# A change to a kernel

A Trainium2 kernel in raw Bass. Each change is traced through the code before it is run; then its result is given, and at the end why.

## The inputs

From the reference program:

~~~python
kernel_name = 'mk_seq_preln_d4_jaxref_r8_07a5ff'
~~~

The reference program's inputs, by name, type and shape:

~~~text
L0_attn_x: float32 [16, 256, 128]
L0_attn_Wqkv: float32 [384, 128]
L0_attn_Wproj: float32 [128, 128]
L0_attn_bproj: float32 [128]
L0_ffn_w_gate: int32 [384, 128]
L0_ffn_w_up: int32 [384, 128]
L0_ffn_w_down: int32 [128, 384]
L1_attn_Wqkv: float32 [128, 384]
L1_attn_bqkv: float32 [384]
L1_attn_Wout: float32 [128, 128]
L1_attn_bout: float32 [128]
L1_ffn_router_w: float32 [16, 128]
L1_ffn_correction_bias: float32 [16]
L1_ffn_gate_w: float32 [16, 128, 32]
L1_ffn_up_w: float32 [16, 128, 32]
L1_ffn_down_w: float32 [16, 32, 128]
L1_ffn_shared_gate_w: float32 [256, 128]
L1_ffn_shared_up_w: float32 [256, 128]
L1_ffn_shared_down_w: float32 [128, 256]
L2_attn_in_proj_w: float32 [128, 128]
L2_attn_conv_w: float32 [128, 1, 4]
L2_attn_conv_b: float32 [128]
L2_attn_W_q: float32 [128, 128]
L2_attn_W_k: float32 [128, 128]
L2_attn_W_v: float32 [128, 128]
L2_attn_W_alpha: float32 [128, 128]
L2_attn_b_alpha: float32 [128]
L2_attn_W_beta: float32 [128, 128]
L2_attn_b_beta: float32 [128]
L2_attn_out_proj_w: float32 [128, 128]
L2_ffn_W1: float32 [512, 128]
L2_ffn_b1: float32 [512]
L2_ffn_W2: float32 [128, 512]
L2_ffn_b2: float32 [128]
L3_attn_Wr: float32 [128, 2]
L3_attn_br: float32 [2]
L3_attn_step_bias: float32 [3]
L3_attn_ln1_g: float32 [128]
L3_attn_ln1_b: float32 [128]
L3_attn_ln2_g: float32 [128]
L3_attn_ln2_b: float32 [128]
L3_attn_ls1: float32 [128]
L3_attn_ls2: float32 [128]
L3_attn_Wqkv: float32 [128, 384]
L3_attn_Wout: float32 [128, 128]
L3_attn_Wgate: float32 [128, 128]
L3_attn_Win_ssm: float32 [128, 256]
L3_attn_conv_w: float32 [128, 1, 4]
L3_attn_conv_b: float32 [128]
L3_attn_Wout_ssm: float32 [128, 128]
L3_attn_Wg: float32 [128, 8]
L3_attn_W1: float32 [8, 128, 256]
L3_attn_W2: float32 [8, 256, 128]
L3_attn_W3: float32 [8, 128, 256]
L3_ffn_router_kernel_DE: float32 [128, 8]
L3_ffn_kernel_gating_EDF: float32 [8, 128, 256]
L3_ffn_kernel_up_EDF: float32 [8, 128, 256]
L3_ffn_kernel_down_EFD: float32 [8, 256, 128]
~~~

## The kernel

This version passes the check below. Parts that the changes do not touch are left out, as marked.

~~~python
from contextlib import ExitStack
import numpy as np
import concourse.bass as bass
from concourse import mybir
F32 = mybir.dt.float32
F32R = mybir.dt.float32r
BF16 = mybir.dt.bfloat16
I32 = mybir.dt.int32
ALU = mybir.AluOpType
ACT = mybir.ActivationFunctionType
AX = mybir.AxisListType
P = 128
BATCH, T, C = 16, 256, 128
TILES = BATCH * T // P
BLK = 512
NBLK = BATCH * T // BLK
H, HD = 16, 8
LN_EPS = 1e-5
BIG = 1e30
# ... lines 20 to 31 stand in the diff
    "const": [("ident", 128), ("low", 128), ("upinc", 128), ("gt", 128), ("lvl", 7 * 128), ("bd8", 128), ("bd64", 128),
              ("isl", 2), ("code16", 16), ("code4", 4), ("sel16", 512)],
    "maskc": [("i100", 128), ("mnat", 512)],
}
INTS = 3 * 384
PRIMED = ("kept", "logits_ready", "logits_read", "five_read")
class Signal:
    def __init__(self, sem, per, base):
        self.sem, self.per, self.base = sem, per, base
    def at(self, it, k=None):
        return self.base + it * self.per + (self.per if k is None else k)
# ... lines 43 to 53 left out
class Kernel:
    def __init__(self, nc, ctx, dram):
        self.nc, self.ctx, self.dram = nc, ctx, dram
        self.nsem = 0
        self.events = {}
        self.phases = []
        self.ps = ctx.enter_context(nc.psum_tensor("ps", [P, 8, 512], F32))
        self.X = self.sb("X", [P, TILES, C])
# ... lines 62 to 70 stand in the diff
        at = 4096
        for name in ("l0", "l1a", "l1f"):
            self.alloc_pack(name, self.region[:, at:at + width[name]])
            at += width[name]
# ... lines 75 to 77 left out
        self.alloc_pack("l3m", self.scr2[:, 0:width["l3m"]])
        self.alloc_pack("l3f", self.region[:, 4096:4096 + width["l3f"]])
        self.mpack = self.sb("w_mask", [P, 640], BF16)
        self.neghalf = self.sb("neghalf", [P, 64])
        self.stats = self.sb("stats", [P, 4, 6])
        self.mv = self.sb("mv", [P, 4, 2])
        self.vare = self.sb("vare", [P, 4])
        self.rstd = self.sb("rstd", [P, 4])
        self.xn = self.sb("xn", [P, 4, C])
        self.logits = self.sb("logits", [P, TILES, 16])
        self.combine = self.sb("combine", [P, TILES, 16])
# ... lines 89 to 92 left out
        self.ready = {n: self.sem("weights_ready_" + n) for n in ("l1a", "l3a")}
        self.phase_end = self.sem("phase_end")
    def sb(self, name, shape, dt=F32):
        return self.ctx.enter_context(self.nc.sbuf_tensor(name, shape, dt))
# ... lines 97 to 99 left out
    def signals(self, blocks, **per):
        found = {}
        for name, n in per.items():
            if name not in self.events:
                self.events[name] = [self.sem(name), 1 if name in PRIMED else 0]
            sem, base = self.events[name]
            found[name] = Signal(sem, n, base)
# ... lines 107 to 109 left out
        at, views = 0, {}
# ... lines 111 to 115 left out
    def carve(self, *shapes, base=None):
        out, at = [], 0
        base = self.scr if base is None else base
        for s in shapes:
            n = int(np.prod(s))
            v = base[:, at:at + n]
            if len(s) == 2:
                v = v.rearrange("p (a b) -> p a b", b=s[1])
            elif len(s) == 3:
                v = v.rearrange("p (a b c) -> p a b c", b=s[1], c=s[2])
            elif len(s) == 4:
# ... lines 127 to 132 stand in the diff
        pool.tensor_tensor(self.neghalf[:, 62:63], self.neghalf[:, 60:61], self.neghalf[:, 61:62], ALU.add)
        pool.drain()
    def add_phase(self, **engines):
        self.phases.append(engines)
# ... lines 137 to 143 left out
def bc(ap, shape):
    return ap.broadcast_to(shape)
class Norm:
    def __init__(self, k, tiles, bank, router=None, tail_t=None, scale=None, shift=None, src=None):
        self.k, self.J, self.bank, self.router, self.tail_t = k, tiles, bank, router, tail_t
        self.scale, self.shift, self.src = scale, shift, src
# ... lines 150 to 176 left out
    def pool(self, pool, it):
# ... lines 178 to 183 left out
        if self.router is not None:
            pool.wait_ge(self.e["xt_ready"].sem, self.e["xt_ready"].at(it))
            k.step(pool)
            pool.tensor_copy(k.XT[:, bass.ts(it, self.J * P)], self.tail_t).then_inc(self.e["kept"].sem, 1)
# ... lines 188 to 205 left out
    def act(self, act, it):
# ... lines 207 to 217 left out
        if self.scale is None:
            act.activation(dst, src, ACT.Copy).then_inc(self.e["xt_ready"].sem, 1)
        else:
            act.activation(dst, src, ACT.Identity, bias=self.shift, scale=self.scale).then_inc(self.e["xt_ready"].sem, 1)
# ... lines 222 to 228 left out
def phase_setup(k):
    nc = k.nc
    ln = Norm(k, 4, 0)
    def sp(sp):
        for name in ("const", "l0"):
            sp.dma_start(k.wload[name], k.dram[name]).then_inc(k.arrive[name], 16)
        sp.dma_start(k.X[:, :, :], k.dram["x"]).then_inc(k.arrive["x"], 16)
# ... lines 236 to 259 left out
    k.add_phase(sp=sp, pool=pool, dve=dve, act=act, pe=pe)
def phase_linear_attention(k):
    nc, ps, w, cst = k.nc, k.ps, k.w["l0"], k.w["const"]
    e = k.signals(NBLK, xs_ready=1, q_ready=1, kv_ready=1, neg_ready=2, exp_ready=2, phi_ready=1, v_ready=1,
# ... lines 264 to 270 stand in the diff
        return ap.rearrange("p (b t) c -> p b t c", b=2)
    def pool(pool):
        pool.memset(vb[:, :, 128:129], 1.0)
        def body(it):
# ... lines 275 to 277 left out
            pool.tensor_copy(xs, k.XT[:, bass.ts(it, BLK)]).then_inc(e["xs_ready"].sem, 1)
            ln.pool(pool, it)
        over(pool, NBLK, body)
    def pe(pe):
        pe.wait_ge(k.arrive["l0"], 16)
        def body(it, late):
            if begun(it):
                pe.wait_ge(e["phi_ready"].sem, e["phi_ready"].at(it - 1))
            pe.matmul(ps[:, 0, :], w["wq"], k.XT[:, bass.ts(it, BLK)], start=True, stop=True).then_inc(e["q_ready"].sem, 1)
# ... lines 287 to 307 left out
            if begun(it):
                pe.wait_ge(e["proj_read"].sem, e["proj_read"].at(it - 1))
            for j in range(4):
                ins = pe.matmul(ps[:, 6, j * P:(j + 1) * P], oT[:, j * P:(j + 1) * P], w["wproj"], start=True, stop=True)
            ins.then_inc(e["proj_ready"].sem, 1)
        over_late(pe, NBLK, body, lambda it: ln.pe(pe, it))
    def act(act):
        def body(it, late):
# ... lines 316 to 323 left out
            act.activation(vb[:, :, 0:128].rearrange("p (b t) c -> p b t c", b=2), kpart(128),
                           ACT.Copy).then_inc(e["v_ready"].sem, 1)
        over_late(act, NBLK, body, lambda it: ln.act(act, it))
    def dve(dve):
        dve.wait_ge(k.arrive["l0"], 16)
        def body(it):
# ... lines 330 to 352 left out
            if begun(it):
                dve.wait_ge(e["proj_ready"].sem, e["proj_ready"].at(it - 1))
            dve.tensor_tensor(oT, ps[:, 4, :], rden, ALU.mult).then_inc(e["norm_ready"].sem, 1)
            dve.wait_ge(e["proj_ready"].sem, e["proj_ready"].at(it))
            dve.tensor_tensor(tmp, ps[:, 6, :].rearrange("p (j c) -> p j c", c=P),
                              w["bproj"].rearrange("p (a c) -> p a c", a=1).broadcast_to([P, 4, P]),
                              ALU.add).then_inc(e["proj_read"].sem, 1)
# ... lines 360 to 366 left out
def phase_ffn(k, w, chunks, per_y, func=ACT.Silu, b1=None, comb_t=None, routed=0, comb=None, finish=None, ln=None,
              pre=None, store=None):
    nc, ps = k.nc, k.ps
# ... lines 370 to 374 left out
    sil, hT, acc, hu, tmp = k.carve((2, 512), (2, 512), (4, 128), (512,), (4, 128))
    gate, up, down = w
    def pe(pe):
        if pre:
            pre(pe)
        def gu(it, c):
# ... lines 381 to 397 left out
            if c < routed:
                pe.matmul(ps[:, 6, :], k.w["const"]["sel16"][0:16, c * P:(c + 1) * P],
                          comb_t[0:16, bass.ts(it, BLK)], start=True, stop=True).then_inc(e["spread"].sem, 1)
# ... lines 401 to 423 left out
        def late(it):
            if ln:
                ln.pe(pe, it)
                if ln.router is not None:
                    ln.pe_route(pe, it)
# ... lines 429 to 452 left out
        def late(it):
            if ln:
                ln.act(act, it)
                if ln.router is not None:
                    ln.act_route(act, it)
        over_late(act, NBLK, body, late)
    def dve(dve):
        def body(it):
# ... lines 461 to 471 left out
            for c in range(chunks):
                if gated:
# ... lines 474 to 480 left out
                    if c < routed:
                        dve.tensor_tensor(hu, ps[:, s, :], sil[:, c % 2, :], ALU.mult)
                        dve.drain()
                        dve.wait_ge(e["spread"].sem, e["spread"].at(it, c + 1))
# ... lines 485 to 525 left out
def spread_last(ap, m):
    return ap.rearrange("p (n a) -> p n a", a=1).broadcast_to([P, ap.shape[1], m])
def phase_route_groups(k, comb_t):
    nc, ps, cst, w = k.nc, k.ps, k.w["const"], k.w["l1f"]
    e = k.signals(1, bounded=1, score_exp=1, combined=1)
    t = k.signals(NBLK, staged=1, comb_turned=1, comb_kept=1)
    expn, score, sb, eq, picked, sel, top, gs, g1, g2, geq, stage = k.carve(
        (32, 16), (32, 16), (32, 16), (32, 16), (32, 16), (32, 16), (256,), (32, 4), (32, 4), (32, 4), (32, 4), (4, 16))
    def act(act):
        act.wait_ge(e["bounded"].sem, e["bounded"].at(0))
        act.activation(expn, expn, ACT.Exp, scale=-1.0).then_inc(e["score_exp"].sem, 1)
        def body(it):
            act.wait_ge(t["comb_turned"].sem, t["comb_turned"].at(it))
            act.activation(comb_t[0:16, bass.ts(it, BLK)], ps[0:16, 0, :], ACT.Copy).then_inc(t["comb_kept"].sem, 1)
# ... lines 540 to 550 left out
    def pool(pool):
        pool.wait_ge(e["combined"].sem, e["combined"].at(0))
        def body(it):
# ... lines 554 to 556 left out
            pool.tensor_copy(stage, k.combine[:, bass.ts(it, 4), :]).then_inc(t["staged"].sem, 1)
        over(pool, NBLK, body)
    def dve(dve):
        dve.wait_ge(k.arrive["l1f"], 16)
# ... lines 561 to 601 left out
def phase_route_two(k, renormalise):
    cst = k.w["const"]
# ... lines 604 to 614 left out
    def dve(dve):
        dve.tensor_reduce(top[:, 0:TILES], k.logits[:, :, 0:8], AX.X, ALU.max)
        dve.drain()
        dve.tensor_tensor(v, k.logits[:, :, 0:8], spread_last(top[:, 0:TILES], 8),
                          ALU.subtract).then_inc(e["shifted"].sem, 1)
# ... lines 620 to 631 left out
        if soft:
            dve.tensor_reduce(pair[:, 1, :], v, AX.X, ALU.max)
            dve.drain()
            dve.tensor_tensor(pair[:, 0, :], pair[:, 1, :], pair[:, 0, :], ALU.subtract).then_inc(s["gap_ready"].sem, 1)
# ... lines 636 to 648 left out
        else:
# ... lines 650 to 653 left out
            dve.tensor_reduce(top[:, 0:TILES], sel, AX.X, ALU.add)
# ... lines 655 to 657 left out
            dve.reciprocal(top[:, TILES:2 * TILES], top[:, 0:TILES])
            dve.drain()
            dve.tensor_tensor(k.combine[:, :, 0:8], sel, spread_last(top[:, TILES:2 * TILES], 8), ALU.mult)
    k.add_phase(act=act, dve=dve)
def over_staged(eng, n, body, late, stages):
    body(0, lambda stage: None)
    with eng.Fori(1, n) as it:
        body(it, lambda stage: late(it - 1, stage))
    for stage in range(stages):
        late(n - 1, stage)
# ... lines 668 to 681 stand in the diff
        return ps[:, n // 2, (n % 2) * 256:(n % 2) * 256 + 256]
# ... lines 683 to 688 stand in the diff
            pool.drain()
            pool.tensor_scalar(bm[:, 0:4], w["bq"], cst["isl"][:, 0:1], None, ALU.mult)
            pool.tensor_scalar(bm[:, 4:8], w["bk"], cst["isl"][:, 1:2], None, ALU.mult)
        else:
            pool.memset(bm, 0.0)
        pool.drain().then_inc(k.ready[name], 1)
        def body(it, late):
            if begun(it):
                pool.wait_ge(e["proj_in"].sem, e["proj_in"].at(it - 1))
            k.step(pool)
            pool.tensor_copy(xs, k.XT[:, bass.ts(it, 256)]).then_inc(e["xs_ready"].sem, 1)
            late(0)
        over_staged(pool, BATCH, body, lambda it, stage: ln.pool(pool, it), 1)
    def pe(pe):
        pe.wait_ge(k.ready[name], 1)
        pe.wait_ge(k.arrive["mask"], 16)
        pe.wait_ge(k.arrive["l1f"], 16)
        def scores(it, u):
            g, b = u // 2, 2 * (u % 2)
            for qt in range(2):
                for a in range(2):
                    r = slice(64 * (u % 2) + 32 * a, 64 * (u % 2) + 32 * a + 32)
                    ins = pe.matmul(ps[:, b + a, qt * 256:(qt + 1) * 256], qa[r, g, qt * P:(qt + 1) * P], ka[r, g, :],
                                    start=True, stop=not causal)
                if causal:
                    for a in range(2):
                        ins = pe.matmul(ps[:, b + a, qt * 256:(qt + 1) * 256], i100, mnat[:, qt * 256:(qt + 1) * 256],
                                        start=False, stop=True)
            ins.then_inc(e["nat_ready"].sem, 1)
        def turn(it, h):
            u, a = h // 2, h % 2
            if h >= 2:
                pe.wait_ge(e["low_ready"].sem, e["low_ready"].at(it, h - 1))
            for kt in range(2):
                for qt in range(2):
                    at = kt * 256 + qt * P
                    ins = pe.transpose(ps[:, 4 + a, at:at + P], Pn[:, u % 2, a, qt * 256 + kt * P:qt * 256 + (kt + 1) * P],
# ... lines 726 to 740 stand in the diff
            if begun(it):
                pe.wait_ge(e["prob_ready"].sem, e["prob_ready"].at(it - 1, 7))
            for n in range(8):
                if n == 4 and begun(it):
                    pe.wait_ge(e["prob_ready"].sem, e["prob_ready"].at(it - 1))
                wn = (w["wq"] if n % 2 == 0 else w["wk"])[:, (n // 2) * P:(n // 2 + 1) * P]
                ins = pe.matmul(proj(n), wn, x, start=True, stop=True)
                if n % 2:
                    ins.then_inc(e["proj_in"].sem, 1)
            late(0)
            pe.wait_ge(e["xs_ready"].sem, e["xs_ready"].at(it))
            for t in range(2):
                ins = pe.matmul(values_ps[:, t * P:(t + 1) * P], xs[:, t * P:(t + 1) * P], w["wv"], start=True,
                                stop=not biased)
                if biased:
# ... lines 756 to 766 stand in the diff
                    scores(it, u + 2)
                if u == 0:
                    pe.wait_ge(e["split_ready"].sem, e["split_ready"].at(it))
                for h in (2 * u, 2 * u + 1):
# ... lines 771 to 797 stand in the diff
                ln.pe(pe, it)
            if stage == 4:
                ln.pe_route(pe, it)
        over_staged(pe, BATCH, body, late, 5)
    def act(act):
        act.wait_ge(k.ready[name], 1)
        def exponentials(it, h):
# ... lines 805 to 807 left out
            if u >= 2:
                act.wait_ge(e["prob_turned"].sem, e["prob_turned"].at(it, h - 3))
            for qt in range(2):
                ins = act.activation(Pn[:, u % 2, a, qt * 256:(qt + 1) * 256],
                                     ps[:, 2 * (u % 2) + a, qt * 256:(qt + 1) * 256], ACT.Exp,
                                     bias=nf[:, u % 2, qt, a:a + 1], accum_out=sums[:, qt, h:h + 1])
            if a == 1:
                ins.then_inc(e["prob_ready"].sem, 1)
        def body(it, late):
            for n in range(8):
                if n % 2 == 0:
                    act.wait_ge(e["proj_in"].sem, e["proj_in"].at(it, n // 2 + 1))
                    if n >= 4:
                        act.wait_ge(e["split_ready"].sem, e["split_ready"].at(it, n // 2 - 1))
                side = 4 * (n % 2) + n // 2
                act.activation(th[:, n % 4, :], proj(n), ACT.Identity, bias=bm[:, side:side + 1],
                               scale=cst["isl"][:, n % 2:n % 2 + 1]).then_inc(e["half_ready"].sem, 1)
# ... lines 825 to 832 stand in the diff
            exponentials(it, 1)
# ... lines 834 to 845 stand in the diff
                if h == 15:
# ... lines 847 to 854 stand in the diff
                ln.act_route(act, it)
        over_staged(act, BATCH, body, late, 3)
    def dve(dve):
        dve.wait_ge(k.ready[name], 1)
        def maxima(it, u):
            dve.wait_ge(e["nat_ready"].sem, e["nat_ready"].at(it, u + 1))
            b = 2 * (u % 2)
            dve.tensor_reduce(nf[:, u % 2].rearrange("p q a -> p a q"),
                              ps[:, b:b + 2, :].rearrange("p a (q s) -> p a q s", q=2), AX.X, ALU.max,
                              negate=True).then_inc(e["max_ready"].sem, 1)
        def body(it, late):
            late(0)
            for n in range(8):
                dve.wait_ge(e["half_ready"].sem, e["half_ready"].at(it, (n | 1) + 1))
                dst = (ka if n % 2 else qa)[:, n // 2, :]
                b = zero[:, 0:1] if not biased else (w["bk"] if n % 2 else w["bq"])[:, n // 2:n // 2 + 1]
                ins = dve.scalar_tensor_tensor(dst, proj(n), b, th[:, n % 4, :].bitcast(F32), ALU.add, ALU.subtract)
# ... lines 872 to 879 stand in the diff
            for u in range(8):
                if u < 6:
# ... lines 882 to 888 stand in the diff
                if u == 4:
                    late(3)
# ... lines 891 to 903 stand in the diff
                ln.stats(dve, it)
            if stage == 3:
                ln.normalise(dve, it)
        over_staged(dve, BATCH, body, late, 4)
    k.add_phase(pool=pool, pe=pe, act=act, dve=dve)
def conv_taps(dve, c, x, cw, cb):
    dve.tensor_scalar(c, x, cw[:, 3:4], cb, ALU.mult, ALU.add)
    for n in range(1, 4):
        dve.drain()
        dve.scalar_tensor_tensor(c[:, :, n:T], x[:, :, 0:T - n], cw[:, 3 - n:4 - n], c[:, :, n:T], ALU.mult, ALU.add)
# ... lines 914 to 916 left out
def phase_delta_inputs(k, qkv, alpha, beta):
    nc, ps, w = k.nc, k.ps, k.w["l2a"]
    e = k.signals(NBLK, xp_ready=1, conv_ready=1, conv_gate=1, xc_ready=1, five_ready=1, gates_ready=1,
                  gates_kept=1, squares=1, norms_ready=1, inverse_norms=1, five_read=1)
    c, sg, xc, gz, sq, n2, rn, ab = k.carve(
# ... lines 922 to 945 left out
        def late(it):
            act.wait_ge(e["five_ready"].sem, e["five_ready"].at(it))
            act.activation(sq, ps[:, 1:5, 0:256], ACT.Square).then_inc(e["squares"].sem, 1)
            act.wait_ge(e["gates_ready"].sem, e["gates_ready"].at(it))
            act.activation(gz, gz, ACT.Sigmoid).then_inc(e["gates_kept"].sem, 1)
# ... lines 951 to 961 left out
            conv_taps(dve, two(c), two(ps[:, 0, :]), w["cw"], w["cb"])
# ... lines 963 to 967 left out
        def late(it):
            dve.wait_ge(e["five_ready"].sem, e["five_ready"].at(it))
            dve.tensor_tensor(gz[:, 1], tiles4(ps[:, 5, :]), row4(w["bb"]), ALU.add)
            dve.wait_ge(e["squares"].sem, e["squares"].at(it))
            dve.tensor_tensor(gz[:, 0], ps[:, 1:5, 384:512], row4(w["ba"]), ALU.add).then_inc(e["gates_ready"].sem, 1)
            dve.tensor_reduce(n2.rearrange("p a b -> p (a b)"), sq.rearrange("p a (b d) -> p (a b) d", d=64), AX.X, ALU.add)
            dve.drain()
            dve.tensor_scalar(n2, n2, 1e-24, None, ALU.max).then_inc(e["norms_ready"].sem, 1)
            dve.wait_ge(e["gates_kept"].sem, e["gates_kept"].at(it))
            dve.tensor_reduce(ab, gz.rearrange("p a j (h d) -> p (a j h) d", d=64), AX.X, ALU.add)
            dve.drain()
            dve.tensor_scalar(alpha[:, bass.ts(it, 4), :], ab[:, 0:8].rearrange("p (j h) -> p j h", h=2), 1.0 / 64, None,
                              ALU.mult)
            dve.tensor_scalar(beta[:, bass.ts(it, 4), :], ab[:, 8:16].rearrange("p (j h) -> p j h", h=2), 1.0 / 64, None,
                              ALU.mult)
            dve.tensor_scalar(ab[:, 8:16], ab[:, 8:16], 1.0 / 64, None, ALU.mult)
            dve.drain()
            dve.wait_ge(e["inverse_norms"].sem, e["inverse_norms"].at(it))
            for j in range(4):
                t = it * 4 + j
                dve.tensor_tensor(qkv[:, t, 0:256].rearrange("p (b d) -> p b d", d=64),
                                  ps[:, 1 + j, 0:256].rearrange("p (b d) -> p b d", d=64), spread_last(rn[:, j, :], 64),
                                  ALU.mult)
                ins = dve.tensor_tensor(qkv[:, t, 256:384].rearrange("p (b d) -> p b d", d=64),
                                        ps[:, 1 + j, 256:384].rearrange("p (b d) -> p b d", d=64),
                                        spread_last(ab[:, 8 + 2 * j:10 + 2 * j], 64), ALU.mult)
            ins.then_inc(e["five_read"].sem, 1)
            dve.drain()
        over_late(dve, NBLK, body, late)
    k.add_phase(pe=pe, act=act, pool=pool, dve=dve)
def phase_decays(k, alpha, la, gam):
    ps, cst = k.ps, k.w["const"]
# ... lines 1000 to 1007 left out
    def pe(pe):
# ... lines 1009 to 1011 left out
        pe.matmul(ps[:, 0, 64:128], cst["gt"], flat, start=True, stop=True).then_inc(e["log_sums"].sem, 1)
    k.add_phase(dve=dve, act=act, pe=pe)
def phase_delta_rule(k, qkv, beta, la, gam):
    nc, ps, cst, w = k.nc, k.ps, k.w["const"], k.w["l2a"]
# ... lines 1016 to 1024 left out
    at = [0]
# ... lines 1026 to 1036 left out
    U, S, R, QS, O, oT, tmp = more(4, 128), more(2, 128), more(2, 128), more(2, 128), more(4, 128), more(512,), more(4, 128)
    bv, wk = nat[:, :, 3, :], None
# ... lines 1039 to 1044 left out
    def pool(pool):
        def body(it):
# ... lines 1047 to 1067 left out
            pool.tensor_tensor(ratio, ratio, row4(cst["upinc"], 8), ALU.mult).then_inc(e["ratio_ready"].sem, 1)
            ln.pool(pool, it)
        over(pool, NBLK, body)
    def pe(pe):
        def body(it, late):
            pe.wait_ge(e["copied"].sem, e["copied"].at(it))
            if begun(it):
                pe.wait_ge(e["proj_read"].sem, e["proj_read"].at(it - 1))
# ... lines 1076 to 1144 left out
            pe.wait_ge(e["oT_kept"].sem, e["oT_kept"].at(it))
            for t in range(4):
                ins = pe.matmul(ps[:, 6, t * P:(t + 1) * P], oT[:, t * P:(t + 1) * P], w["wout"], start=True, stop=True)
            ins.then_inc(e["proj_ready"].sem, 1)
        over_late(pe, NBLK, body, lambda it: ln.pe(pe, it))
    def act(act):
        def body(it, late):
            act.wait_ge(e["qk_turned"].sem, e["qk_turned"].at(it))
            act.activation(kqT.rearrange("p t n c -> p t (n c)"), ps[:, 0:4, 0:384], ACT.Copy).then_inc(e["qk_kept"].sem, 1)
# ... lines 1154 to 1160 left out
            act.activation(U.rearrange("p (b c) d -> p c b d", c=2)[:, 0], tiles4(ps[:, 0, 0:256]),
                           ACT.Copy).then_inc(e["u0_kept"].sem, 1)
            act.wait_ge(e["u1_ready"].sem, e["u1_ready"].at(it))
            act.activation(U.rearrange("p (b c) d -> p c b d", c=2)[:, 1], tiles4(ps[:, 3, 0:256]),
                           ACT.Copy).then_inc(e["u1_kept"].sem, 1)
            act.wait_ge(e["o_turned"].sem, e["o_turned"].at(it))
            act.activation(oT, ps[:, 5, :], ACT.Copy).then_inc(e["oT_kept"].sem, 1)
        over_late(act, NBLK, body, lambda it: ln.act(act, it))
    def dve(dve):
        def body(it):
# ... lines 1171 to 1192 left out
                        dve.tensor_tensor(Xm[:, us, :], row4(cst["ident"]), T1[:, us, :], ALU.subtract)
                        ins = dve.tensor_tensor(XTm[:, us, :], row4(cst["ident"]), tiles4(ps[:, 3 * hf + 2, :]), ALU.subtract)
# ... lines 1195 to 1201 left out
            dve.tensor_tensor(S, tiles4(ps[:, 1, 0:256]), row4(cst["bd64"], 2), ALU.mult).then_inc(e["s_kept"].sem, 1)
# ... lines 1203 to 1210 left out
            dve.tensor_tensor(R, bv.rearrange("p (b c) d -> p c b d", c=2)[:, 1], R, ALU.subtract).then_inc(e["rhs_ready"].sem, 1)
# ... lines 1212 to 1217 left out
            dve.wait_ge(e["proj_ready"].sem, e["proj_ready"].at(it))
            xb = k.X[:, bass.ts(it, 4), :]
            dve.tensor_tensor(xb, xb, tiles4(ps[:, 6, :]), ALU.add)
            dve.drain().then_inc(e["proj_read"].sem, 1)
# ... lines 1222 to 1224 left out
def phase_ternary(k, names):
    ps, cst, w = k.ps, k.w["const"], k.w["l2f"]
# ... lines 1227 to 1256 left out
def phase_mix_inputs(k, xp, ssm, gate, wsum, rest):
    nc, ps, w, cst = k.nc, k.ps, k.w["l3a"], k.w["const"]
    e = k.signals(NBLK, xs_ready=1, xz_ready=1, nat_in=1, z_gate=1, g_gate=1, r_biased=1, r_kept=1,
                  conv_ready=1, conv_gate=1, ssm_in=1, ssm_out=1, ssm_read=1, gg_used=1)
    xs, c, sg, zg, u, gg, r, al, hl, tm = k.carve(
        (512,), (512,), (512,), (512,), (512,), (4, 128), (4, 4), (4, 1), (3, 4), (4, 4))
    def pool(pool):
        def body(it):
# ... lines 1265 to 1267 left out
            pool.tensor_copy(xs, k.XT[:, bass.ts(it, BLK)]).then_inc(e["xs_ready"].sem, 1)
# ... lines 1269 to 1283 left out
        def late(it):
            pe.wait_ge(e["ssm_in"].sem, e["ssm_in"].at(it))
            for j in range(4):
                ins = pe.matmul(ps[:, 4, j * P:(j + 1) * P], u[:, j * P:(j + 1) * P], w["wssm"], start=True, stop=True)
            ins.then_inc(e["ssm_out"].sem, 1)
# ... lines 1289 to 1305 left out
            conv_taps(dve, two(c), two(ps[:, 0, :]), w["cw"], w["cb"])
# ... lines 1307 to 1311 left out
            dve.tensor_tensor(r[:, :, 1:4], tm[:, :, 1:2].broadcast_to([P, 4, 3]), row4(w["sb"]), ALU.add)
# ... lines 1313 to 1338 left out
        def late(it):
            dve.wait_ge(e["ssm_out"].sem, e["ssm_out"].at(it))
            for j in range(4):
                ins = dve.tensor_scalar(ssm[:, it * 4 + j, :], ps[:, 4, j * P:(j + 1) * P],
                                        rest[:, bass.ds(it * 4 + j, 1)], None, ALU.mult)
            ins.then_inc(e["ssm_read"].sem, 1)
        over_late(dve, NBLK, body, late)
    k.add_phase(pe=pe, act=act, pool=pool, dve=dve)
def eight_layers(nc, dram):
    with ExitStack() as ctx:
        k = Kernel(nc, ctx, dram)
        region = lambda at, n: k.region[:, at:at + n * TILES].rearrange("p (t c) -> p t c", t=TILES)
        X = k.X
        phase_setup(k)
        phase_linear_attention(k)
        def add_y(bias=None):
            def finish(dve, it, acc, tmp, e):
                y = tiles4(k.ps[:, 4, :])
                xb = X[:, bass.ts(it, 4), :]
                if bias is None:
                    dve.tensor_tensor(xb, xb, y, ALU.add)
                else:
                    dve.tensor_tensor(tmp, y, row4(bias), ALU.add)
                    dve.drain()
                    dve.tensor_tensor(xb, xb, tmp, ALU.add)
# ... lines 1364 to 1366 left out
        phase_ffn(k, (w[:, 0:384], w[:, 384:768], w[:, 768:1152]), 3, 3, finish=add_y(), ln=Norm(k, 4, 7))
        def add_attention(dve, it, y, tmp, e):
            dve.tensor_tensor(tmp, y, row4(k.w["l1a"]["bout"], 2), ALU.add).then_inc(e["proj_read"].sem, 1)
            dve.drain()
# ... lines 1371 to 1379 stand in the diff
        phase_ffn(k, (w["gate"], w["up"], w["down"]), 6, 6, routed=4, comb_t=comb_t, finish=add_y(), ln=Norm(k, 4, 7))
        qkv = region(0, 384)
        heads = lambda at: k.small[:, at:at + 64].rearrange("p (t h) -> p t h", h=2)
# ... lines 1383 to 1397 left out
        def blend(dve, it, y, tmp, e):
            tl = bass.ts(it, 2)
            dve.tensor_tensor(tmp, y, gate[:, tl, :], ALU.mult).then_inc(e["proj_read"].sem, 1)
            dve.drain()
            dve.tensor_tensor(tmp, tmp, ssm[:, tl, :], ALU.add)
            dve.drain()
            dve.tensor_tensor(tmp, tmp, row4(w["ls1"], 2), ALU.mult)
            dve.drain()
# ... lines 1406 to 1412 stand in the diff
            dve.tensor_tensor(acc, acc, row4(w["ls2"]), ALU.mult)
            dve.drain()
            dve.tensor_tensor(acc, acc, xp[:, bass.ts(it, 4), :], ALU.add)
            dve.drain()
            for j in range(4):
                dve.scalar_tensor_tensor(X[:, it * 4 + j, :], acc[:, j, :], k.small[:, bass.ds(320 + it * 4 + j, 1)],
                                         X[:, it * 4 + j, :], ALU.mult, ALU.add)
# ... lines 1420 to 1427 left out
        tail4 = k.scr2[:, 8192:8704]
# ... lines 1429 to 1436 left out
        def store(e):
            def sp(sp):
                def body(it):
                    sp.wait_ge(e["rows_done"].sem, e["rows_done"].at(it))
                    sp.dma_start(dram["out"][:, bass.ts(it, 4), :], X[:, bass.ts(it, 4), :]).then_inc(k.stored, 16)
# ... lines 1442 to 1499 left out
def rows(a):
    return np.broadcast_to(np.asarray(a).reshape(1, -1), (P, np.asarray(a).size))
def chunked(w):
    n = w.shape[0] // P
    return w.reshape(n, P, w.shape[1]).transpose(1, 0, 2).reshape(P, -1)
def heads_four(w):
    m = w.reshape(w.shape[0], 4, 4, 1, HD)
# ... lines 1507 to 1512 stand in the diff
    c = {"ident": i == j, "low": i >= j, "upinc": i <= j, "gt": i > j}
    c["lvl"] = np.concatenate([(i // (2 * n) == j // (2 * n)) & (i % (2 * n) >= n) & (j % (2 * n) < n)
                               for n in (1, 2, 4, 8, 16, 32, 64)], 1)
    c["bd8"] = i // 8 == j // 8
    c["bd64"] = i // 64 == j // 64
    c["isl"] = np.stack([(np.arange(P) % 32) // 8 >= 2, ((np.arange(P) % 32) // 8) % 2 == 1], 1)
    c["code16"] = rows(16 - np.arange(16))
    c["code4"] = rows(4 - np.arange(4))
    e = np.arange(P)[:, None]
    c["sel16"] = (e < 16) & (e == np.arange(512)[None, :] // 32)
    out = np.concatenate([np.asarray(c[n], f) for n, _ in PACK["const"]], 1)
    q, s = np.arange(P)[:, None], np.arange(T)[None, :]
    m = [np.where(i == j, 100.0, 0.0)]
    m += [np.where(s > q + P * t, -100.0, 0.0) for t in range(2)]
    return out, np.concatenate(m, 1).astype(np.float32)
def layout(x):
    a = {n: np.asarray(v) for n, v in x.items()}
    g = lambda n: a[n]
    w = {}
    qkv = g("L0_attn_Wqkv").T
# ... lines 1533 to 1539 stand in the diff
                    gate=np.concatenate([flat(g("L1_ffn_gate_w")), g("L1_ffn_shared_gate_w").T], 1),
                    up=np.concatenate([flat(g("L1_ffn_up_w")), g("L1_ffn_shared_up_w").T], 1),
                    down=np.concatenate([chunked(g("L1_ffn_down_w").reshape(512, P)),
                                         chunked(g("L1_ffn_shared_down_w").T)], 1))
    w["l2a"] = dict(win=g("L2_attn_in_proj_w").T, cw=g("L2_attn_conv_w").reshape(P, 4),
                    cb=g("L2_attn_conv_b").reshape(P, 1),
                    w5=np.concatenate([g("L2_attn_W_" + n).T for n in ("q", "k", "v", "alpha", "beta")], 1),
                    ba=rows(g("L2_attn_b_alpha")), bb=rows(g("L2_attn_b_beta")), wout=g("L2_attn_out_proj_w").T)
    w["l2f"] = dict(w1=g("L2_ffn_W1").T, w2=chunked(g("L2_ffn_W2").T), b1=g("L2_ffn_b1").reshape(4, P).T,
                    b2=rows(g("L2_ffn_b2")))
    n = "L3_attn_"
    qkv = g(n + "Wqkv")
    w["l3a"] = dict(wr=g(n + "Wr"), br=rows(g(n + "br")), sb=rows(g(n + "step_bias")),
                    g1=g(n + "ln1_g").reshape(P, 1), be1=g(n + "ln1_b").reshape(P, 1),
# ... lines 1554 to 1560 stand in the diff
    w["l3f"] = dict(router=g("L3_ffn_router_kernel_DE"), gate=flat(g("L3_ffn_kernel_gating_EDF")),
                    up=flat(g("L3_ffn_kernel_up_EDF")), down=chunked(g("L3_ffn_kernel_down_EFD").reshape(2048, P)))
    out = {name: np.ascontiguousarray(np.concatenate([d[n] for n, _ in PACK[name]], 1)) for name, d in w.items()}
    out["wint"] = np.ascontiguousarray(np.concatenate([g("L0_ffn_w_gate").T, g("L0_ffn_w_up").T,
                                                       chunked(g("L0_ffn_w_down").T)], 1))
    out["x"] = np.ascontiguousarray(g("L0_attn_x").reshape(TILES, P, C).transpose(1, 0, 2))
    out["const"], out["mask"] = constants()
    return out
def kernel(**inputs):
# ... lines 1570 to 1577 left out
    dram["out"] = nc.dram_tensor("out", (P, TILES, C), F32, kind="ExternalOutput").ap()
# ... lines 1579 to 1582 left out
~~~

## The check

Each version is built for the chip and then run in the instruction-level simulator with its race detector on. The run must end, and the outputs must be finite and agree with the reference within bounds. A version can fail by a data race, a semaphore race, a deadlock, NaN or inf, wrong values, a read of memory that it has not written, or a refusal by the build. The simulator fills memory that was never written with NaN and refuses most reads of bytes that still belong to an earlier tile.

## Change 1, to the kernel above

~~~diff
--- before.py
+++ after.py
@@ -20,12 +20,12 @@
 EXP_MIN = -85.0
 PACK = {
     "l0": [("wq", 128), ("wkv", 256), ("wproj", 128), ("bproj", 128)],
-    "l1a": [("wq", 512), ("wk", 512), ("wv", 128), ("wout", 128), ("bq", 4), ("bk", 4), ("bv", 128), ("bout", 128)],
+    "l1a": [("wq", 512), ("wk", 512), ("wv", 128), ("wout", 256), ("bq", 4), ("bk", 4), ("bv", 128), ("bout", 128)],
     "l1f": [("router", 16), ("bias", 16), ("gate", 768), ("up", 768), ("down", 768)],
     "l2a": [("win", 128), ("cw", 4), ("cb", 1), ("w5", 640), ("ba", 128), ("bb", 128), ("wout", 128)],
     "l2f": [("w1", 512), ("w2", 512), ("b1", 4), ("b2", 128)],
     "l3a": [("wr", 2), ("br", 2), ("sb", 3), ("g1", 1), ("be1", 1), ("g2", 1), ("be2", 1), ("ls1", 128), ("ls2", 128),
-            ("wq", 512), ("wk", 512), ("wv", 128), ("wout", 128), ("wgate", 128), ("win", 256), ("cw", 4), ("cb", 1),
+            ("wq", 512), ("wk", 512), ("wv", 128), ("wout", 256), ("wgate", 128), ("win", 256), ("cw", 4), ("cb", 1),
             ("wssm", 128), ("wg", 8)],
     "l3m": [("gate", 2048), ("up", 2048), ("down", 2048)],
     "l3f": [("router", 8), ("gate", 2048), ("up", 2048), ("down", 2048)],
@@ -62,9 +62,9 @@
         self.XT = self.sb("XT", [P, TILES * P])
         self.w, self.wload = {}, {}
         self.region = self.sb("region", [P, TILES * 384])
-        self.scr = self.sb("scr", [P, 5888])
+        self.scr = self.sb("scr", [P, 4992])
         self.scr2 = self.sb("scr2", [P, 9728])
-        self.scr_r = self.sb("scr_r", [P, 7680], F32R)
+        self.scr_r = self.sb("scr_r", [P, 8704], F32R)
         width = {n: sum(c for _, c in PACK[n]) for n in PACK}
         for name in ("const", "l2a", "l2f", "l3a"):
             self.alloc_pack(name, self.sb("w_" + name, [P, width[name]])[:, :])
@@ -127,6 +127,7 @@
                 v = v.rearrange("p (a b c d) -> p a b c d", b=s[1], c=s[2], d=s[3])
             out.append(v)
             at += n
+        print('CARVE', at)
         assert at <= base.shape[1], (at, base.shape)
         return out
     def step(self, pool):
@@ -264,7 +265,8 @@
                   prod_ready=1, bd_ready=1, out_ready=1, norm_ready=1, proj_ready=1, proj_read=1)
     ln = Norm(k, 4, 7)
     xs, qneg, kneg, phq, phk, vb, bd, ksb, rden, oT, tmp = k.carve(
-        (512,), (512,), (4, 128), (512,), (4, 128), (4, 129), (2, 128), (2, 128), (512,), (512,), (4, 128))
+        (512,), (512,), (4, 128), (512,), (4, 128), (4, 129), (2, 128), (2, 128), (512,), (512,), (4, 128),
+        base=k.scr2)
     def kpart(lo):
         return ps[:, 1:3, :].rearrange("p b (t c) -> p b t c", c=256)[:, :, :, lo:lo + 128]
     def four(ap):
@@ -668,14 +670,16 @@
 def phase_attention(k, name, w, biased, causal, finish, ln):
     nc, ps, cst = k.nc, k.ps, k.w["const"]
     e = k.signals(BATCH, xs_ready=1, proj_in=5, half_ready=9, split_ready=5, nat_ready=8, max_ready=8, prob_ready=8,
-                  prob_turned=16, high_ready=16, low_ready=16, av_done=16, rden_ready=1, heads_ready=1, heads_turned=1,
-                  oT_kept=1, proj_ready=1, proj_read=1)
-    xs, O, both, rden, sums, oT, nf, bm, tmp, zero = k.carve(
-        (256,), (2, 128), (2 * H, HD), (2 * H,), (2, H), (256,), (2, 2, 2), (8,), (2, 128), (8,),
-        base=k.scr)
+                  prob_turned=16, high_ready=16, low_ready=16, av_done=16, rden_ready=1, rden_turned=1, rden_kept=1,
+                  heads_ready=1, proj_ready=1, proj_read=1)
+    xs, oT, rden, spread, rT, sums, nf, bm, tmp, zero = k.carve(
+        (256,), (512,), (2 * H,), (2 * H, 2 * HD), (512,), (2, H), (2, 2, 2), (8,), (2, 128), (8,), base=k.scr)
     Pn, = k.carve((2, 2, 512), base=k.scr2[:, 6144:8192])
-    qa, ka, th, V, Pt = k.carve((4, 256), (4, 256), (4, 256), (2, H, 2 * HD), (2, 2, 1024), base=k.scr_r)
-    Pt = Pt.rearrange("p b s (a c) -> p b s a c", a=2)
+    qa, ka, V, slots = k.carve((4, 256), (4, 256), (2, 2, 8 * 144), (2, 2, 512), base=k.scr_r)
+    Pt = [slots[:, n] for n in range(2)]
+    th = Pt[0].rearrange("p s (a c) -> p (s a) c", a=2)
+    vh = V.rearrange("p t g (i c) -> p t g i c", c=144)
+    vsrc = ps[:, 5, 0:256].rearrange("p (t g i d) -> p t g i d", t=2, g=2, d=HD)
     i100, mnat = k.mpack[:, 0:128], k.mpack[:, 128:640]
     values_ps = ps[:, 5, 0:256]
     def proj(n):
@@ -683,6 +687,7 @@
     def pool(pool):
         pool.wait_ge(k.arrive[name], 16)
         pool.memset(zero, 0.0)
+        pool.memset(V.bitcast(F32), 0.0)
         pool.tensor_scalar(w["wq"], w["wq"], float(HD) ** -0.5, None, ALU.mult)
         if biased:
             pool.tensor_scalar(w["bq"], w["bq"], float(HD) ** -0.5, None, ALU.mult)
@@ -726,15 +731,13 @@
                                        cst["ident"])
             ins.then_inc(e["prob_turned"].sem, 1)
         def values(it, h):
-            u, a = h // 2, h % 2
             pe.wait_ge(e["low_ready"].sem, e["low_ready"].at(it, h + 1))
-            for qt in range(2):
+            g, i = h // 8, h % 8
+            for kt in range(2):
                 for s in range(2):
-                    for kt in range(2):
-                        at = kt * 256 + qt * P
-                        ins = pe.matmul(ps[:, 6, (qt * H + h) * 16:(qt * H + h + 1) * 16],
-                                        Pt[:, u % 2, s, a, at:at + P], V[:, kt, h, :],
-                                        start=(s == 0 and kt == 0), stop=(s == 1 and kt == 1))
+                    ins = pe.matmul(ps[:, 6, g * 256:(g + 1) * 256], V[:, kt, g, P * i:P * (i + 1)],
+                                    Pt[h % 2][:, s, kt * 256:(kt + 1) * 256],
+                                    start=(i == 0 and kt == 0 and s == 0), stop=(i == 7 and kt == 1 and s == 1))
             ins.then_inc(e["av_done"].sem, 1)
         def body(it, late):
             x = k.XT[:, bass.ts(it, 256)]
@@ -756,11 +759,11 @@
                     ins = pe.matmul(values_ps[:, t * P:(t + 1) * P], cst["upinc"][0:1, :], w["bv"][0:1, :], start=False,
                                     stop=True)
             ins.then_inc(e["proj_in"].sem, 1)
+            late(1)
             pe.wait_ge(e["split_ready"].sem, e["split_ready"].at(it, 2))
             scores(it, 0)
             pe.wait_ge(e["split_ready"].sem, e["split_ready"].at(it, 4))
             scores(it, 1)
-            late(1)
             for u in range(8):
                 pe.wait_ge(e["prob_ready"].sem, e["prob_ready"].at(it, u + 1))
                 if u < 6:
@@ -771,27 +774,31 @@
                     turn(it, h)
                     if u:
                         values(it, h - 2)
-                if u == 1:
+                if u == 0:
                     late(2)
-                if u == 4:
+                if u == 5:
                     late(3)
                 if u == 6:
                     late(4)
+            values(it, 14)
         def late(it, stage):
             if stage == 0:
-                values(it, 14)
                 values(it, 15)
             if stage == 1:
                 pe.wait_ge(ln.e["logits_read"].sem, ln.e["logits_read"].at(it - 1))
+                pe.wait_ge(e["rden_ready"].sem, e["rden_ready"].at(it))
+                for g in range(2):
+                    for t in range(2):
+                        ins = pe.transpose(ps[:, 7, g * 256 + t * P:g * 256 + (t + 1) * P],
+                                           spread[:, t * H + 8 * g:t * H + 8 * g + 8, :].rearrange("p a b -> p (a b)"),
+                                           cst["ident"])
+                ins.then_inc(e["rden_turned"].sem, 1)
+            if stage == 2:
                 pe.wait_ge(e["heads_ready"].sem, e["heads_ready"].at(it))
                 for t in range(2):
-                    ins = pe.transpose(ps[:, 7, t * P:(t + 1) * P], O[:, t, :], cst["ident"])
-                ins.then_inc(e["heads_turned"].sem, 1)
-            if stage == 2:
-                pe.wait_ge(e["oT_kept"].sem, e["oT_kept"].at(it))
-                for t in range(2):
-                    ins = pe.matmul(ps[:, 7, 256 + t * P:256 + (t + 1) * P], oT[:, t * P:(t + 1) * P], w["wout"],
-                                    start=True, stop=True)
+                    for g in range(2):
+                        ins = pe.matmul(ps[:, 7, 256 + t * P:256 + (t + 1) * P], oT[:, g * 256 + t * P:g * 256 + (t + 1) * P],
+                                        w["wout"][:, g * P:(g + 1) * P], start=(g == 0), stop=(g == 1))
                 ins.then_inc(e["proj_ready"].sem, 1)
             if stage == 3:
                 pe.wait_ge(e["proj_read"].sem, e["proj_read"].at(it))
@@ -825,8 +832,10 @@
             act.wait_ge(e["proj_in"].sem, e["proj_in"].at(it))
             if begun(it):
                 act.wait_ge(e["av_done"].sem, e["av_done"].at(it - 1))
-            act.activation(V[:, :, :, 0:HD], values_ps.rearrange("p (t h d) -> p t h d", t=2, d=HD),
-                           ACT.Copy).then_inc(e["half_ready"].sem, 1)
+            for t in range(2):
+                ins = act.activation(vh[:, t, :, :, 0:HD], vsrc[:, t], ACT.Copy)
+            ins.then_inc(e["half_ready"].sem, 1)
+            late(0)
             if begun(it):
                 act.wait_ge(e["rden_ready"].sem, e["rden_ready"].at(it - 1))
             exponentials(it, 0)
@@ -834,12 +843,10 @@
             for h in range(H):
                 if h < H - 2:
                     exponentials(it, h + 2)
-                if h == 1:
-                    late(0)
                 act.wait_ge(e["prob_turned"].sem, e["prob_turned"].at(it, h + 1))
-                if h >= 4:
-                    act.wait_ge(e["av_done"].sem, e["av_done"].at(it, h - 3))
-                act.activation(Pt[:, h // 2 % 2, 0, h % 2, :], ps[:, 4 + h % 2, :], ACT.Copy).then_inc(
+                if h >= 2:
+                    act.wait_ge(e["av_done"].sem, e["av_done"].at(it, h - 1))
+                act.activation(Pt[h % 2][:, 0, :], ps[:, 4 + h % 2, :], ACT.Copy).then_inc(
                     e["high_ready"].sem, 1)
                 if h == 11:
                     late(1)
@@ -847,8 +854,8 @@
                     late(2)
         def late(it, stage):
             if stage == 0:
-                act.wait_ge(e["heads_turned"].sem, e["heads_turned"].at(it))
-                act.activation(oT, ps[:, 7, 0:256], ACT.Copy).then_inc(e["oT_kept"].sem, 1)
+                act.wait_ge(e["rden_turned"].sem, e["rden_turned"].at(it))
+                act.activation(rT, ps[:, 7, :], ACT.Copy).then_inc(e["rden_kept"].sem, 1)
             if stage == 1:
                 ln.act(act, it)
             if stage == 2:
@@ -872,8 +879,10 @@
                 if n % 2:
                     ins.then_inc(e["split_ready"].sem, 1)
             dve.wait_ge(e["half_ready"].sem, e["half_ready"].at(it))
-            dve.tensor_tensor(V[:, :, :, HD:2 * HD], values_ps.rearrange("p (t h d) -> p t h d", t=2, d=HD),
-                              V[:, :, :, 0:HD].bitcast(F32), ALU.subtract).then_inc(e["split_ready"].sem, 1)
+            for t in range(2):
+                ins = dve.tensor_tensor(vh[:, t, :, :, HD:2 * HD], vsrc[:, t], vh[:, t, :, :, 0:HD].bitcast(F32),
+                                        ALU.subtract)
+            ins.then_inc(e["split_ready"].sem, 1)
             maxima(it, 0)
             late(1)
             maxima(it, 1)
@@ -882,7 +891,8 @@
                     maxima(it, u + 2)
                 for a in range(2):
                     dve.wait_ge(e["high_ready"].sem, e["high_ready"].at(it, 2 * u + a + 1))
-                    dve.tensor_tensor(Pt[:, u % 2, 1, a, :], ps[:, 4 + a, :], Pt[:, u % 2, 0, a, :].bitcast(F32),
+                    h = 2 * u + a
+                    dve.tensor_tensor(Pt[h % 2][:, 1, :], ps[:, 4 + a, :], Pt[h % 2][:, 0, :].bitcast(F32),
                                       ALU.subtract).then_inc(e["low_ready"].sem, 1)
                 if u == 2:
                     late(2)
@@ -891,13 +901,13 @@
         def late(it, stage):
             if stage == 0:
                 dve.wait_ge(e["prob_ready"].sem, e["prob_ready"].at(it))
-                dve.reciprocal(rden, sums.rearrange("p t h -> p (t h)")).then_inc(e["rden_ready"].sem, 1)
+                dve.reciprocal(rden, sums.rearrange("p t h -> p (t h)"))
+                dve.drain()
+                dve.tensor_copy(spread, spread_last(rden, 2 * HD)).then_inc(e["rden_ready"].sem, 1)
             if stage == 1:
                 dve.wait_ge(e["av_done"].sem, e["av_done"].at(it))
-                dve.tensor_reduce(both, ps[:, 6, :].rearrange("p (h s d) -> p h d s", s=2, d=HD), AX.X, ALU.add)
-                dve.drain()
-                dve.tensor_tensor(O.rearrange("p t (h d) -> p (t h) d", d=HD), both, spread_last(rden, HD),
-                                  ALU.mult).then_inc(e["heads_ready"].sem, 1)
+                dve.wait_ge(e["rden_kept"].sem, e["rden_kept"].at(it))
+                dve.tensor_tensor(oT, ps[:, 6, :], rT, ALU.mult).then_inc(e["heads_ready"].sem, 1)
             if stage == 2:
                 dve.wait_ge(e["proj_ready"].sem, e["proj_ready"].at(it))
                 finish(dve, it, ps[:, 7, 256:512].rearrange("p (t c) -> p t c", c=P), tmp, e)
@@ -1371,9 +1381,9 @@
             xb = X[:, bass.ts(it, 2), :]
             dve.tensor_tensor(xb, xb, tmp, ALU.add)
             dve.drain()
-        tail_t = k.sb("tail_t", [P, 256])
+        tail_t = k.scr2[:, 8704:8960]
         phase_attention(k, "l1a", k.w["l1a"], True, True, add_attention,
-                        Norm(k, 2, 7, router=k.w["l1f"]["router"], tail_t=tail_t[:, :]))
+                        Norm(k, 2, 7, router=k.w["l1f"]["router"], tail_t=tail_t))
         comb_t = k.region[:, 0:TILES * P]
         phase_route_groups(k, comb_t)
         w = k.w["l1f"]
@@ -1406,7 +1416,7 @@
             dve.tensor_tensor(xp[:, tl, :], xp[:, tl, :], tmp, ALU.add)
             dve.drain()
         phase_attention(k, "l3a", w, False, False, blend,
-                        Norm(k, 2, 7, router=w["wg"], tail_t=tail_t[:, :], scale=w["g2"], shift=w["be2"],
+                        Norm(k, 2, 7, router=w["wg"], tail_t=tail_t, scale=w["g2"], shift=w["be2"],
                              src=lambda t: xp[:, t, :]))
         phase_route_two(k, "sum")
         def halted(dve, it, acc, tmp, e):
@@ -1507,6 +1517,9 @@
     return np.broadcast_to(m, (w.shape[0], 4, 4, 4, HD)).reshape(w.shape[0], 512)
 def heads_four_bias(b):
     return np.broadcast_to(b.reshape(4, 4, 1, HD), (4, 4, 4, HD)).reshape(4, P).T
+def heads_halves(w):
+    m = w.reshape(H, 1, HD, C)
+    return chunked(np.broadcast_to(m, (H, 2, HD, C)).reshape(2 * C, C))
 def constants():
     f = np.float32
     i, j = np.arange(P)[:, None], np.arange(P)[None, :]
@@ -1533,7 +1546,7 @@
     w["l0"] = dict(wq=qkv[:, 0:128], wkv=qkv[:, 128:384], wproj=g("L0_attn_Wproj").T, bproj=rows(g("L0_attn_bproj")))
     qkv, b = g("L1_attn_Wqkv"), g("L1_attn_bqkv")
     w["l1a"] = dict(wq=heads_four(qkv[:, 0:128]), wk=heads_four(qkv[:, 128:256]), wv=qkv[:, 256:384],
-                    wout=g("L1_attn_Wout"), bq=heads_four_bias(b[0:128]), bk=heads_four_bias(b[128:256]),
+                    wout=heads_halves(g("L1_attn_Wout")), bq=heads_four_bias(b[0:128]), bk=heads_four_bias(b[128:256]),
                     bv=rows(b[256:384]), bout=rows(g("L1_attn_bout")))
     flat = lambda m: m.transpose(1, 0, 2).reshape(P, -1)
     w["l1f"] = dict(router=g("L1_ffn_router_w").T, bias=rows(g("L1_ffn_correction_bias")),
@@ -1554,7 +1567,7 @@
                     g2=g(n + "ln2_g").reshape(P, 1), be2=g(n + "ln2_b").reshape(P, 1),
                     ls1=rows(g(n + "ls1")), ls2=rows(g(n + "ls2")),
                     wq=heads_four(qkv[:, 0:128]), wk=heads_four(qkv[:, 128:256]), wv=qkv[:, 256:384],
-                    wout=g(n + "Wout"), wgate=g(n + "Wgate"), win=g(n + "Win_ssm"),
+                    wout=heads_halves(g(n + "Wout")), wgate=g(n + "Wgate"), win=g(n + "Win_ssm"),
                     cw=g(n + "conv_w").reshape(P, 4), cb=g(n + "conv_b").reshape(P, 1), wssm=g(n + "Wout_ssm"),
                     wg=g(n + "Wg"))
     w["l3m"] = dict(gate=flat(g(n + "W1")), up=flat(g(n + "W3")), down=chunked(g(n + "W2").reshape(2048, P)))
~~~

### Trace

**Step 1. The hunks.**
- `PACK`: `wout` goes from 128 to 256 columns in `l1a` and `l3a`.
- `scr` 5888 to 4992, `scr_r` 7680 to 8704.
- `carve` prints its total.
- Linear attention carves from `scr2`.
- `phase_attention`: semaphores `rden_turned` and `rden_kept` in, `heads_turned` and `oT_kept` out. `V` becomes (2,2,1152), `th` becomes a view of `Pt[0]`, two P slots remain.
- `pool`: memset of `V`.
- `values`: V stationary, P moving, bank 6.
- PE: `late(1)` earlier, `late(2)` at u 0, `late(3)` at u 5, `values(it,14)` in the body, new stages 1 and 2 on bank 7.
- ACT: V split in two copies, `late(0)` moved, `av_done` wait tightened, `rT` copy.
- DVE: V low split, low P into `Pt[h % 2]`, `spread` copy, `oT` product.
- `tail_t` moves to `scr2[:, 8704:8960]`. `heads_halves` builds the new `wout`.

**Step 2. Space.** `scr` -896, `scr_r` +1024, `w_l3a` +128, `tail_t` -256 columns sum to 0 bytes. `l1a` lives in `region`: 4096 + 640 + 1672 + 2336 = 8744, below 12288. `scr_r`: 1024 + 1024 + 4608 + 2048 = 8704, exact. Attention on `scr`: 256+512+32+512+512+32+8+8+256+8 = 2136. Linear attention: eight of 512, one of 516, two of 256 make 5124, below 9728. FFN takes 3584 and grouped routing 3904, both below 4992. The scratch sum of the delta rule is in lines left out.

**Step 3. V windows.** Head i of a group sits at 144i to 144i+15, and the stationary window is 128i to 128i+127. For i = 0 the data is at row 0; for i = 3 at 432 - 384 = 48; for i = 7 at 1008 - 896 = 112. Does a neighbour fall in? For i = 7, head 6 ends at 880, below 896; for i = 3, head 4 starts at 576, above 511. Every other column is zero from `pool.memset(V.bitcast(F32), 0.0)`, whose following `pool.drain().then_inc(k.ready[name], 1)` precedes PE, ACT and DVE, all of which wait on it. Later writes touch only the 16 data columns, so zeros last.

**Step 4. Accumulation in bank 6.** Group g spans heads 8g to 8g+7. `start` is true only at i 0, kt 0, s 0. The second group's start at h = 8 clears the whole bank's written bits; group 0 closed at h = 7. The Trainium skill's PSUM page says the clear takes bits, not data, so group 0's sums survive. P columns kt*256 + query match what `turn` writes. The output is row 16i+d for V high, 16i+8+d for V low, column g*256+query.

**Step 5. Normalisation and projection values.** `rden` index t*16+h, spread to 16 copies, transposed in groups of eight heads, lands at row 16i+x, column g*256+t*128. That is bank 6's layout exactly. `heads_halves` repeats each head's 8 rows twice, and `chunked` gives group g to columns g*128. Adding V high and V low is thus done by the projection. For each t, g 0 starts and g 1 stops before t 1 starts, so no open group loses its bits.

**Step 6. `th` over `Pt[0]`.** Can ACT write `th` of trip 1 while P of head 14 is in use? `values(0,14)` waits `low_ready` 15 and is issued before trip 1's projections. ACT waits `proj_in.at(1, 1)`, incremented by a later matmul; the skill's TensorE page says matmuls complete in program order. Both reader and DVE's low write are finished. In the other direction, ACT's high P for h 0 waits `prob_turned` 1, and `turn(it,0)` follows PE's wait for all five `split_ready`; DVE's reads of `th` come before those.

**Step 7. Two P slots.** At h = 2 ACT waits `av_done` 1, `values(0)`, issued after `turn(2)`. At h = 9 it waits 8, so `values(7)` has freed slot 1. At h = 15 it waits 14, `values(13)`, issued after `turn(15)` and needing only `low_ready` 14. No cycle. Trip 1 reuses slot 1 after ACT's full `av_done.at(it - 1)`; head 15 is issued by PE's `late(0)` before the V projection, so that wait is met.

**Step 8. Bank 6 between trips.** Removing the old heads wait from PE stage 1 could let `values(it,0)` overwrite unread sums. It is first issued at u = 1. PE's `late(2)` at the end of u = 0 waits `heads_ready.at(it-1)`, incremented by the DVE read. Closed there.

**Step 9. Bank 7.** Stage 1 writes all 512 columns. Its wait `logits_read.at(it-1)` is the old guard and follows the stage 3 wait on `proj_read`, so the projection half was read. ACT copies the bank, then `rden_kept`, then DVE's product, then `heads_ready`, then PE's projection into 256:512. That chain orders the read before the write.

**Step 10. Cycles across the moved stages.** DVE `late(0)` needs the previous trip's probabilities. It yields `rden_ready`, PE `late(1)`, then ACT `late(0)`. DVE `late(1)` comes after `maxima(it,0)`, which needs `scores(it,0)`, issued after PE `late(1)` without waiting on heads. At u = 5 PE `late(3)` needs DVE's u 4 normalise. ACT's `late(1)` at h = 11 follows exponentials 13 and `high_ready` 12, enough for PE to finish u 5 and enter u 6. PE stage 4 at u 6 then gets ACT's result. The epilogue runs stages 0 to 4, 0 to 2 and 0 to 3, with each producer stage able to precede its consumer.

**Step 11. Rewritten buffers and counts.** `spread` is rewritten after DVE waited `rden_kept` of the trip before, hence after its transposes. `rT` is rewritten after PE had waited `heads_ready` of the trip before. `oT` is rewritten after `proj_ready`. `sums` stay guarded by `rden_ready`, now on the later copy. The reciprocal is drained before `spread` reads it. Counts hold: `half_ready` 8+1, `split_ready` 4+1, `av_done` 16.

**Step 12. Operand forms.** `vh[:, t, :, :, 0:HD]` and `vsrc[:, t]` have three free dimensions, [2, 8, 8]. The DVE product takes one PSUM input. The memset writes FP32 zeros into bytes read as F32R; the Trainium skill does not say whether a producer rule exists, and zero is unchanged by rounding.

**Step 13. `scr2` residents.** `Pn` ends at 8192, `tail4` at 8704, and `tail_t` starts there; `l3m` covers 0:6144. Whether another early load lands in `scr2` during linear attention, at 0:5124, is in lines left out.

**Step 14. Weighing.** No printed line gives a fault. The riskiest new access is `th` over `Pt[0]`, closed by `values(it, 14)` in the body ahead of the matmul that raises `proj_in`. The leftover risks are unseen users of `scr` and `scr2` and the bitcast memset. The forecast is a pass.

Verdict before the run: it passes the check (chance of passing: 77 in 100).

### Result

The version passed the check.

## Why change 1 passed

A near version failed with a data race:

~~~text
RaceCondition: Single-core race (core 0)
WRITE(scr_r) without proper synchronization with prior op READ(scr_r) which is PE instruction #581, but this WRITE is only synchronized with PE instructions through #574.
Prior Instruction I-592 :  PE Matmult wait:S[low_ready]>=R[PE_tmp_589] out=[dt.float32@ps_set+3328:[[4096, 128], [1, 256]]] in=[dt.float32r@scr_r_set+6656:[[8704, 128], [1, 256]], dt.float32r@scr_r_set+3968:[[8704, 128], [1, 128]]] start_tensor_calc=False stop_tensor_calc=False tile_size=(128, 128) tile_position=(0, 0) 
[cut]
~~~

From that version to this one:

~~~diff
--- before.py
+++ after.py
@@ -760,9 +760,9 @@
                                     stop=True)
             ins.then_inc(e["proj_in"].sem, 1)
+            late(1)
             pe.wait_ge(e["split_ready"].sem, e["split_ready"].at(it, 2))
             scores(it, 0)
             pe.wait_ge(e["split_ready"].sem, e["split_ready"].at(it, 4))
             scores(it, 1)
-            late(1)
             for u in range(8):
                 pe.wait_ge(e["prob_ready"].sem, e["prob_ready"].at(it, u + 1))
@@ -777,11 +777,11 @@
                 if u == 0:
                     late(2)
-                if u == 3:
+                if u == 5:
                     late(3)
-                if u == 5:
+                if u == 6:
                     late(4)
+            values(it, 14)
         def late(it, stage):
             if stage == 0:
-                values(it, 14)
                 values(it, 15)
             if stage == 1:
@@ -836,4 +836,5 @@
                 ins = act.activation(vh[:, t, :, :, 0:HD], vsrc[:, t], ACT.Copy)
             ins.then_inc(e["half_ready"].sem, 1)
+            late(0)
             if begun(it):
                 act.wait_ge(e["rden_ready"].sem, e["rden_ready"].at(it - 1))
@@ -843,6 +844,4 @@
                 if h < H - 2:
                     exponentials(it, h + 2)
-                if h == 1:
-                    late(0)
                 act.wait_ge(e["prob_turned"].sem, e["prob_turned"].at(it, h + 1))
                 if h >= 2:
~~~

The tightest reuse is `th = Pt[0].rearrange(...)`: ACT writes the next trip's half projections into the slot from which head 14's probabilities are multiplied. ACT's only guard is `act.wait_ge(e["proj_in"].sem, ...)`. Here `values(it, 14)` ends PE's body, so its matmuls are queued before the next trip's projections, whose completion raises `proj_in`. The Trainium skill's TensorE page states that matmuls start and complete in program order, so the wait covers the read.

In the near version `values(it, 14)` stood in PE's `late(0)`, called after the eight projection matmuls. The message fits. `scr_r` offset 6656 is 1024 + 1024 + 4608, the start of `Pt[0]`. Offset 3968 is 2048 + 1152 + 6 × 128, so g = 1, i = 6: head 14. PSUM offset 3328 is bank 6, column 256.

The text naming the WRITE is cut; it is likely ACT's `th[:, n % 4, :]` after the first `proj_in`. If PE numbers count matmuls only, #574 is projection n = 1, six more follow, and #581 opens head 14. The deciding rule comes from code and message: of PE's own work, a semaphore covers only what PE issued up to its increment. `values(it, 15)` may stay late: it reads `Pt[1]`, outside `th`, and ACT waits for full `av_done` before changing V.

On a chip. No chip run of this version is shown, and a pass in the simulator leaves that open.

The trace in hindsight. The forecast was right. Step 6 decided it: it asked about `th` over `Pt[0]` and closed it with `values(0,14)` ahead of `proj_in`, the order whose absence the near run reports. Step 7 separately covers head 15 in slot 1. The recount confirms 8744, 2136, 5124, 3584, 3904 and 8704 columns, and waits of 1, 8 and 14 on `av_done`. Steps 2 and 13 left the delta rule's scratch and early residents of `scr2` to omitted lines, and step 12 left the bitcast memset open; the pass settles these for build and simulator only. Step 10's router hand-offs also partly rest on omitted `Norm` lines.

To carry over. When a buffer for the next trip is laid over a slot that the previous trip's deferred matmuls still read, check that those matmuls are issued before the very matmul whose semaphore the overwriting engine waits on. Moving such a read into a late stage can place it behind that increment.
